# A change to a kernel

A Trainium2 kernel in raw Bass. Each change is traced through the code before it is run; then its result is given, and at the end why.

## The inputs

From the reference program:

~~~python
kernel_name = 'mk_adaln_d1_jaxref_r2_35e9e3'
~~~

The reference program's inputs, by name, type and shape:

~~~text
L0_attn_x: float32 [4, 2048, 512]
L0_attn_Wq: float32 [512, 512]
L0_attn_bq: float32 [512]
L0_attn_Wk: float32 [512, 512]
L0_attn_bk: float32 [512]
L0_attn_Wv: float32 [512, 512]
L0_attn_bv: float32 [512]
L0_attn_Wo: float32 [512, 512]
L0_attn_bo: float32 [512]
L0_ffn_weight: float32 [512, 512]
L0_ffn_bias: float32 [512]
L0_c: float32 [4, 512]
L0_wmod: float32 [512, 3072]
~~~

## The kernel

This version passes the check below. Parts that the changes do not touch are left out, as marked.

~~~python
from contextlib import ExitStack
import concourse.bass as bass
from concourse import mybir
def adaln_block(nc, x, wq, wk, wv, wo, wffn, wmod, c_t, bq_t, bk_t, bv_t, bo, bffn, out):
    f32 = mybir.dt.float32
    f32r = mybir.dt.float32r
    fp8 = mybir.dt.float8e4
    ALU = mybir.AluOpType
    ACT = mybir.ActivationFunctionType
    AX = mybir.AxisListType.X
    P = 128
    NB, S, D = x.shape
    KB = D // P
    TT = 4
    CT = TT * P
    CB = S // CT
    NCH = NB * CB
    BLK = 32
    NBLK = D // BLK
# ... lines 20 to 24 left out
    LN_EXP_SET = "natural_log_exp_and_others"
    GELU_SET = "gelu_apprx_tanh_and_others"
    K_, V_, Q_ = range(3)
# ... lines 28 to 37 left out
    with ctx:
        def sb(name, shape, dt=f32):
            return ctx.enter_context(nc.sbuf_tensor(name, shape, dt))
        def sem(name):
            return ctx.enter_context(nc.semaphore(name))
        w_hi = sb("w_hi", [P, 3, KB, D], f32r)
        w_lo = sb("w_lo", [P, 3, KB, D], f32r)
# ... lines 45 to 52 left out
        u_hi, u_lo = hu_hi[:, 1], hu_lo[:, 1]
        ek = sb("ek", [P, CT])
        eq = sb("eq", [P, CT])
        q_ring = sb("q_ring", [P, CB, KB, CT])
        ltb = sb("ltb", [P, 4, CT])
        lt = ltb[:, 0:2]
        tb = ltb[:, 2:4]
        xb = sb("xb", [P, 2, D])
        h2 = sb("h2", [P, 2, D])
        y8 = sb("y8", [P, 2, D], fp8)
        xd_hi = sb("xd_hi", [P, 2, KB, P], f32r)
        xd_lo = sb("xd_lo", [P, 2, KB, P], f32r)
        ysc = sb("ysc", [P, D])
        rows = sb("rows", [P, 5, D])
        ident = sb("ident", [P, P])
        sel = sb("sel", [64, P], f32r)
        bo_rows = sb("bo_rows", [64, D], f32r)
        sa_hl = sb("sa_hl", [P, KB, 2, NB], f32r)
# ... lines 71 to 90 left out
        na = sb("na", [P, KB])
# ... lines 92 to 95 left out
        amax = sb("amax", [P, TT, NBLK])
        s64 = sb("s64", [P, TT, NBLK])
        r64 = sb("r64", [P, TT, NBLK])
        qkv_ps = [ctx.enter_context(nc.psum_tensor(f"qkv_ps{i}", [P, CT], f32)) for i in range(3)]
        ta_ps = [ctx.enter_context(nc.psum_tensor(f"ta_ps{i}", [P, CT], f32)) for i in range(2)]
        tx_ps = ctx.enter_context(nc.psum_tensor("tx_ps", [P, CT], f32))
# ... lines 102 to 107 stand in the diff
        w_ld = [sem(f"w_ld{i}") for i in range(3)]
        wmod_ld = [sem(f"wmod_ld{i}") for i in range(6)]
        wffn_ld, bo_ld, bf_ld = sem("wffn_ld"), sem("bo_ld"), sem("bf_ld")
        xb_ld = [sem(f"xb_ld{i}") for i in range(2)]
        rows_st = sem("rows_st")
# ... lines 113 to 120 stand in the diff
        sta_ok = sem("sta_ok")
        rsa_ok = sem("rsa_ok")
        xn_ok = sem("xn_ok")
        ca_ok = sem("ca_ok")
        t_done = sem("t_done")
        hhi_ok, hlo_ok = sem("hhi_ok"), sem("hlo_ok")
        mm_done = sem("mm_done")
        ek_e, eq_e = sem("ek_e"), sem("eq_e")
        k_ok, v_ok, q_ok = sem("k_ok"), sem("v_ok"), sem("q_ok")
        kv_s = sem("kv_s")
        x_ok, ln_ok, r0_ok, t_ok, u_ok, uhi_ok = map(
            sem, ("x_ok", "ln_ok", "r0_ok", "t_ok", "u_ok", "uhi_ok"))
        gelu_ok, gg_ok = sem("gelu_ok"), sem("gg_ok")
        stb_ok = sem("stb_ok")
        rsb_ok = sem("rsb_ok")
        qn = sem("qn")
        xd_ok, x2b_ok, xhi_ok = map(sem, ("xd_ok", "x2b_ok", "xhi_ok"))
        START = 1
        r1_ok, ulo_ok, o_done, x2_ok, xt_done, xlo_ok, f_done, y_ok, fin_ok = from_start = [
            sem(s) for s in ("r1_ok", "ulo_ok", "o_done", "x2_ok", "xt_done", "xlo_ok", "f_done", "y_ok", "fin_ok")]
        block = ctx.enter_context(nc.Block())
# ... lines 142 to 148 stand in the diff
        @block.sync
        def _(sp):
            def load_xa(j):
                wait_apart(sp, t_done, KB * (j + 1))
                sp.dma_start(xa[:, :, :], x_v[(j + 1) & (NCH - 1)]).then_inc(xa_ld, 16)
            def load_xb(i, t):
                sp.wait_ge(x2_ok, START + (TT * i + t - 1 if t >= 2 else TT * i))
                sp.dma_start(xb[:, t % 2, :], x_v[i][:, t, :]).then_inc(xb_ld[t % 2], 16)
            def store(i, t, gs):
                sp.wait_ge(fin_ok, START + TT * i + t + 1)
                sp.dma_start(out_v[i][:, t, :], xg[:, gs, t, :]).then_inc(out_st[t], 16)
# ... lines 160 to 192 left out
            with nc.sync.Fori(1, NB) as n:
                load_rows(n - 1)
                with nc.sync.Fori(0, CB) as c:
                    j = n * CB + c
                    i = j - CB
                    load_xa(j)
                    for t in range(TT):
                        load_xb(i, t)
# ... lines 201 to 212 stand in the diff
                load_xb(i + 1, 3)
                store(i, 3, slot(i))
            for t in range(TT):
                store(NCH - 1, t, slot(NCH - 1))
            for t in range(TT):
                sp.wait_ge(out_st[t], 16 * (START + NCH))
        @block.tensor
        def _(pe):
            def product(psum, parts, start=True, stop=True):
                for m, (a, b) in enumerate(parts):
                    last = pe.matmul(psum, a, b, start=start and m == 0, stop=stop and m == len(parts) - 1)
# ... lines 224 to 226 left out
            def transpose_a(j, kb):
# ... lines 228 to 231 left out
                for t in range(TT):
                    last = pe.transpose(ta_ps[kb % 2][:, t * P:(t + 1) * P], xa[:, t, kb * P:(kb + 1) * P], ident[:, :])
                last.then_inc(t_done, 1)
            def qkv(j, fb, which, hs=0):
# ... lines 236 to 238 left out
                for kb in range(KB):
# ... lines 240 to 242 left out
                    last = product(qkv_ps[which][:, :], split3(w_hi[:, which, kb, f], w_lo[:, which, kb, f],
# ... lines 244 to 246 left out
            def attn_out(i, t, banks):
                if t == 0:
                    pe.wait_ge(uhi_ok, KB * (i + 1))
                    pe.wait_ge(ulo_ok, START + KB * (i + 1))
                k = slice(t * P, (t + 1) * P)
                product(banks[t][:, :],
                        [p for kb in range(KB) for p in split3(u_hi[:, kb, k], u_lo[:, kb, k],
                                                               wo_hi[:, kb, :], wo_lo[:, kb, :])]
                        + [(sel[:, :], bo_rows[:, :])]).then_inc(o_done, 1)
            def transpose_x(i, t):
                pe.wait_ge(xd_ok, TT * i + t + 1)
                pe.wait_ge(xlo_ok, START + TT * i + t)
                for kb in range(KB):
                    last = pe.transpose(tx_ps[:, kb * P:(kb + 1) * P], h2[:, t % 2, kb * P:(kb + 1) * P], ident[:, :])
                last.then_inc(xt_done, 1)
# ... lines 262 to 267 left out
            def mod_row(psum, wm):
                for kb in range(KB):
                    last = pe.matmul(psum[0:NB, :], st[:, kb, :], wm[:, kb, :], start=kb == 0, stop=kb == KB - 1)
                return last
            def row_to_columns(m):
                for ob in range(KB):
                    col = (m * KB + ob) * NB
                    last = pe.transpose(tx_ps[:, col:col + NB], h2[0:NB, m, ob * P:(ob + 1) * P], ident[0:NB, 0:NB])
                last.then_inc(col_ok, 1)
# ... lines 277 to 284 stand in the diff
            pe.wait_ge(silu_v, 3)
            pe.wait_ge(wmod_ld[1], 16)
            mod_row(o_ps[0], q_ring[:, 3]).then_inc(casa_ok, 1)
            pe.wait_ge(ident_ok, 2)
            transpose_a(0, 0)
            transpose_a(0, 1)
            pe.wait_ge(casa_cp, 1)
# ... lines 292 to 296 left out
            for fb in range(KB):
                for which in (K_, V_, Q_):
                    if fb == 0:
                        pe.wait_ge(w_hi_ok, which + 1)
                        pe.wait_ge(w_lo_ok, which + 1)
                    if fb == KB - 1 and which == Q_:
                        transpose_a(1, 2)
                        transpose_a(1, 3)
                    qkv(0, fb, which)
                    if fb == 0 and which == K_:
                        pe.wait_ge(casa_cp, 2)
                        row_to_columns(1)
# ... lines 309 to 325 stand in the diff
            pe.wait_ge(row_cp, KB)
            for kb in range(KB):
                if kb == 3:
                    pe.wait_ge(wd_lo_ok, 1)
                for t in range(TT):
                    last = pe.transpose(WD_BANKS[kb][:, t * P:(t + 1) * P], g[:, t, kb * P:(kb + 1) * P], ident[:, :])
                last.then_inc(wd_t, 1)
# ... lines 333 to 347 left out
            with nc.tensor.Fori(1, NB) as n:
                with nc.tensor.Fori(0, CB) as c:
# ... lines 350 to 357 left out
                    def ffn_(t):
                        if t < 2:
                            pe.wait_ge(gelu_ok, TT * i + t + 3)
                        else:
                            pe.wait_ge(y_ok, START + TT * i + t - 1)
                        ffn(i, t)
                    for fb in range(2):
                        for which in (K_, V_, Q_):
                            qkv(j, fb, which)
# ... lines 367 to 378 stand in the diff
                    qkv(j, 3, Q_)
                    transpose_a(j + 1, 0)
                    transpose_a(j + 1, 1)
# ... lines 382 to 384 left out
                    transpose_a(j + 1, 3)
                    ffn_(3)
            pe.wait_ge(k_ok, KB * NCH)
# ... lines 388 to 411 stand in the diff
                act.wait_ge(t_done, KB * j + kb + 1)
                if kb == 0:
                    if free is not None:
                        act.wait_ge(mm_done, free)
                    act.wait_ge(ca_ok, j + 1)
                nc.scalar.activation(hu_hi[:, hs, kb, :], ta_ps[kb % 2][:, :], ACT.Identity,
                                     scale=ca_cur[:, kb:kb + 1]).then_inc(hhi_ok, 1)
            def exp_of(j, fb, which):
# ... lines 420 to 430 left out
                nc.scalar.activation(e[:, :], e[:, :], ACT.Identity, bias=1.0, scale=-1.0).then_inc(done, 1)
            def log_x(i, c, fb):
                act.wait_ge(x_ok, KB * i + fb + 1)
                act.wait_ge(r1_ok, START + (KB * i + fb - 1 if fb else KB * i))
                nc.scalar.activation(lt[:, fb % 2, :], q_ring[:, c, fb, :], ACT.Ln, bias=1.0).then_inc(ln_ok, 1)
# ... lines 436 to 447 stand in the diff
                act.wait_ge(out_st[t], 16 * (START + stored))
                nc.scalar.activation(xg[:, gs, t, :], bank[:, :], ACT.Gelu_apprx_tanh).then_inc(gelu_ok, 1)
            def xd_high(i, t):
                act.wait_ge(xt_done, START + TT * i + t + 1)
                act.wait_ge(f_done, START + (TT * i + t - 1 if t else TT * i))
                nc.scalar.activation(xd_hi[:, t % 2, :, :].rearrange(flat), tx_ps[:, :],
                                     ACT.Identity).then_inc(xhi_ok, 1)
# ... lines 455 to 486 left out
            with nc.scalar.Fori(1, NB) as n:
                act.wait_ge(bcur_ok, n + 1)
                with nc.scalar.Fori(0, CB) as c:
# ... lines 490 to 504 left out
                    exp_of(j, 1, K_)
                    u_high(i, 3, n - 1)
                    exp_of(j, 1, Q_)
                    nc.scalar.preload_act_table_set(GELU_SET)
                    for t in range(TT):
                        gelu(i, t, 1, o_ps[t % 2], i)
                    nc.scalar.preload_act_table_set(LN_EXP_SET)
# ... lines 512 to 519 stand in the diff
                    h_high(j + 1, 1)
# ... lines 521 to 531 stand in the diff
            for fb in range(2):
                first_recip(i, fb)
            u_high(i, 0, NB - 1)
            log_x(i, 0, 2)
            first_recip(i, 2)
            u_high(i, 1, NB - 1)
            log_x(i, 0, 3)
# ... lines 539 to 567 stand in the diff
                wait_apart(pool, sta_ok, 5 * (j + 1))
# ... lines 569 to 577 stand in the diff
                    pool.wait_ge(rows_ld, 16 * (n + 1))
                wait_apart(pool, gelu_ok, TT * i + t + 1)
                nc.gpsimd.tensor_tensor(xg[:, gs, t, :], xg[:, gs, t, :], rows[:, GA, :], ALU.mult).then_inc(gg_ok, 1)
            def rstd_b(i, t):
                s = TT * i + t
                wait_apart(pool, stb_ok, 2 * s + 2)
                nc.gpsimd.tensor_scalar(veb[:, t:t + 1], mvb[:, t, 1:2], LN_EPS, None, ALU.add).then_inc(rsb_ok, 1)
                pool.wait_ge(rsb_ok, 2 * s + 1)
                nc.gpsimd.tensor_tensor(rsb[:, t:t + 1], veb[:, t:t + 1], mhalf[:, 0:1], ALU.pow).then_inc(rsb_ok, 1)
            def dequant(i, t):
                s = TT * i + t
                wait_apart(pool, qn, 6 * s + 6)
                nc.gpsimd.tensor_tensor(h2[:, t % 2, :].rearrange("p (b e) -> p b e", e=BLK),
                                        y8[:, t % 2, :].rearrange("p (b e) -> p b e", e=BLK),
                                        s64[:, t, :].unsqueeze(2).to_broadcast([P, NBLK, BLK]),
                                        ALU.mult).then_inc(xd_ok, 1)
            def add_bias(i, t, gs):
                wait_apart(pool, qn, 6 * (TT * i + t) + 6)
                nc.gpsimd.tensor_tensor(xg[:, gs, t, :], xg[:, gs, t, :], rows[:, GBB, :], ALU.add).then_inc(x2b_ok, 1)
            def final(i, t, gs):
                s = TT * i + t
                pool.wait_ge(y_ok, START + s + 1)
                wait_apart(pool, x2b_ok, s + 1)
                nc.gpsimd.tensor_tensor(xg[:, gs, t, :], xg[:, gs, t, :], ysc[:, :], ALU.add).then_inc(fin_ok, 1)
# ... lines 602 to 611 left out
            rstd_a(0)
            rstd_a(1)
            with nc.gpsimd.Fori(1, CB) as j:
                rstd_a(j + 1)
            with nc.gpsimd.Fori(1, NB) as n:
                with nc.gpsimd.Fori(0, CB) as c:
                    j = n * CB + c
# ... lines 619 to 684 stand in the diff
                dve.wait_ge(xa_ld, 16 * (j + 1))
                for t in range(TT):
                    last = nc.vector.bn_stats(st6a[:, t, :], xa[:, t, :])
                last.then_inc(sta_ok, 1)
# ... lines 689 to 691 left out
            def norm_a(j):
                dve.wait_ge(rsa_ok, 2 * (j + 1))
                dve.wait_ge(sta_ok, 5 * (j + 1))
                for t in range(TT):
                    nc.vector.tensor_scalar(xa[:, t, :], xa[:, t, :], mva[:, t, 0:1], rsa[:, t:t + 1],
                                            ALU.subtract, ALU.mult).then_inc(xn_ok, 1)
# ... lines 698 to 701 left out
            def h_low(j, kb, hs=0):
                dve.wait_ge(hhi_ok, KB * j + kb + 1)
                nc.vector.scalar_tensor_tensor(out=hu_lo[:, hs, kb, :], in0=ta_ps[kb % 2][:, :], scalar=ca_cur[:, kb:kb + 1],
                                               in1=hu_hi[:, hs, kb, :].bitcast(f32), op0=ALU.mult,
                                               op1=ALU.subtract).then_inc(hlo_ok, 1)
            def k_of(j, fb, c):
                dve.wait_ge(ek_e, 3 * (KB * j + fb) + 3)
                nc.vector.scalar_tensor_tensor(out=ek[:, :], in0=qkv_ps[K_][:, :], scalar=b_cur[:, BK1, fb:fb + 1],
                                               in1=ek[:, :], op0=ALU.add, op1=ALU.max,
                                               accum_out=k_acc[:, fb, bass.ds(c, 1)]).then_inc(k_ok, 1)
            def v_of(j, fb, c):
                dve.wait_ge(mm_done, 3 * (KB * j + fb) + 2)
                dve.wait_ge(k_ok, KB * j + fb + 1)
                nc.vector.scalar_tensor_tensor(out=ek[:, :], in0=qkv_ps[V_][:, :], scalar=b_cur[:, BV, fb:fb + 1],
                                               in1=ek[:, :], op0=ALU.add, op1=ALU.mult,
                                               accum_out=kv_acc[:, fb, bass.ds(c, 1)]).then_inc(v_ok, 1)
            def q_of(j, fb, c, i=None):
                dve.wait_ge(eq_e, 3 * (KB * j + fb) + 3)
                if i is not None:
                    dve.wait_ge(u_ok, KB * i + fb + 1)
                nc.vector.scalar_tensor_tensor(out=q_ring[:, c, fb, :], in0=qkv_ps[Q_][:, :],
                                               scalar=b_cur[:, BQ1, fb:fb + 1], in1=eq[:, :],
                                               op0=ALU.add, op1=ALU.max).then_inc(q_ok, 1)
            def batch_sums(n):
# ... lines 726 to 736 left out
                nc.vector.scalar_tensor_tensor(out=na[:, :], in0=kv[:, :], scalar=-1.0, in1=rk[:, :],
                                               op0=ALU.mult, op1=ALU.mult).then_inc(kv_s, 1)
            def x_of(i, c, fb):
# ... lines 740 to 788 stand in the diff
                dve.wait_ge(xhi_ok, TT * i + t + 1)
                nc.vector.tensor_tensor(xd_lo[:, t % 2, :, :].rearrange(flat), tx_ps[:, :],
                                        xd_hi[:, t % 2, :, :].rearrange(flat).bitcast(f32),
                                        ALU.subtract).then_inc(xlo_ok, 1)
            def y_of(i, t):
                dve.wait_ge(f_done, START + TT * i + t + 1)
                dve.wait_ge(fin_ok, START + TT * i + t)
                nc.vector.tensor_tensor(ysc[:, :], o_ps[t % 2][:, :], rows[:, GB, :], ALU.mult).then_inc(y_ok, 1)
# ... lines 797 to 831 left out
            nc.vector.tensor_copy(h2[0:NB, 1, :], o_ps[1][0:NB, :]).then_inc(casa_cp, 1)
            h_low(0, 2)
            h_low(0, 3)
            w_low(1)
            dve.wait_ge(col_ok, 2)
            sa_ps = tx_ps[:, KB * NB:2 * KB * NB].rearrange("p (k n) -> p k n", n=NB)
            nc.vector.tensor_copy(sa_hl[:, :, 0, :], sa_ps).then_inc(sa_ok, 1)
# ... lines 839 to 847 stand in the diff
            dve.wait_ge(bias_cp, 3)
            for m, dst in ((K_, BK), (V_, BV), (Q_, BQ)):
                nc.vector.tensor_tensor(b_all[:, :, dst, :], sum_ps[:, m, 0], b_all[:, :, dst, :], ALU.add).then_inc(bias_cp, 1)
            dve.wait_ge(bias_cp, 6)
            for src, dst in ((BK, BK1), (BQ, BQ1)):
                nc.vector.tensor_scalar(b_all[:, :, dst, :], b_all[:, :, src, :], 1.0, None,
                                        ALU.add).then_inc(bias_cp, 1)
# ... lines 855 to 926 left out
            with nc.vector.Fori(1, NB) as n:
# ... lines 928 to 930 left out
                with nc.vector.Fori(0, CB) as c:
# ... lines 932 to 938 left out
                    u_low(i, 0)
                    newton(i, c, 2)
                    v_of(j, 0, c)
                    u_low(i, 1)
                    newton(i, c, 3)
                    q_of(j, 0, c, i)
                    u_low(i, 2)
# ... lines 946 to 980 stand in the diff
            dve.wait_ge(kv_s, 6 * NB)
            i = NCH - CB
            for fb in range(KB):
                x_of(i, 0, fb)
            newton(i, 0, 0)
            newton(i, 0, 1)
            u_low(i, 0)
            newton(i, 0, 2)
            u_low(i, 1)
            newton(i, 0, 3)
# ... lines 991 to 1036 stand in the diff
           L0_attn_bo, L0_ffn_weight, L0_ffn_bias, L0_c, L0_wmod):
    import numpy as np
    import concourse.bacc as bacc
    from concourse.bass_utils import run_bass_kernel_spmd
# ... lines 1041 to 1056 left out
~~~

## The check

Each version is built for the chip and then run in the instruction-level simulator with its race detector on. The run must end, and the outputs must be finite and agree with the reference within bounds. A version can fail by a data race, a semaphore race, a deadlock, NaN or inf, wrong values, a read of memory that it has not written, or a refusal by the build. The simulator fills memory that was never written with NaN and refuses most reads of bytes that still belong to an earlier tile.

## Change 1, to the kernel above

~~~diff
--- before.py
+++ after.py
@@ -102,6 +102,8 @@
         o_ps = [ctx.enter_context(nc.psum_tensor(f"o_ps{i}", [P, D], f32)) for i in range(2)]
         WD_BANKS = [tx_ps, *o_ps, tx_ps]
         OUT_BANKS = [*qkv_ps, ta_ps[0]]
+        SAW_BANKS = [*o_ps, tx_ps]
+        SAW_ROOM = (h2[:, 0], h2[:, 1], ysc)
         MOD_ROWS = (GA, GB, SB, CB1)
         MOD_ROOM = ((2, q_ring[:, 1]), (5, q_ring[:, 2]), (3, ltb), (4, q_ring[:, 1]))
         c_ld, braw_ld, xa_ld, wo_ld, rows_ld = map(sem, ("c_ld", "braw_ld", "xa_ld", "wo_ld", "rows_ld"))
@@ -113,8 +115,8 @@
         out_st = [sem(f"out_st{i}") for i in range(TT)]
         mhalf_ok, ident_ok, silu_e, silu_v, w_hi_ok, w_lo_ok = map(
             sem, ("mhalf_ok", "ident_ok", "silu_e", "silu_v", "w_hi_ok", "w_lo_ok"))
-        casa_ok, casa_cp, col_ok, ca1_ok, sa_ok, bias_ok, bias_cp, bcur_ok = map(
-            sem, ("casa_ok", "casa_cp", "col_ok", "ca1_ok", "sa_ok", "bias_ok", "bias_cp", "bcur_ok"))
+        casa_ok, casa_cp, col_ok, ca1_ok, sa_ok, saw_ok, saw_cp, bias_ok, bias_cp, bcur_ok = map(
+            sem, ("casa_ok", "casa_cp", "col_ok", "ca1_ok", "sa_ok", "saw_ok", "saw_cp", "bias_ok", "bias_cp", "bcur_ok"))
         row_ok, row_cp, row_st, rows_fin, wd_q, wd_t, wd_hi_ok, wd_lo_ok, wo_hi_ok, wo_lo_ok, bo_hi_ok, bo_lo_ok, sel_ok = map(
             sem, ("row_ok", "row_cp", "row_st", "rows_fin", "wd_q", "wd_t", "wd_hi_ok", "wd_lo_ok", "wo_hi_ok", "wo_lo_ok",
                   "bo_hi_ok", "bo_lo_ok", "sel_ok"))
@@ -142,7 +144,7 @@
         slot = lambda j: j & 1
         flat = "p k t -> p (k t)"
         passed = {e: sem(f"passed_{name}") for name, e in
-                  (("sp", nc.sync), ("pool", nc.gpsimd), ("dve", nc.vector))}
+                  (("sp", nc.sync), ("pool", nc.gpsimd), ("dve", nc.vector), ("act", nc.scalar))}
         def wait_apart(eng, s, value):
             eng.wait_ge(s, value)
             eng.sem_inc(passed[eng], 1)
@@ -201,12 +203,14 @@
                     for t in range(TT):
                         store(i, t, 1)
             load_rows(NB - 1)
-            for t in range(TT):
-                load_xb(NCH - CB, t)
+            load_xb(NCH - CB, 0)
+            load_xb(NCH - CB, 1)
+            load_xb(NCH - CB, 2)
+            load_xb(NCH - CB, 3)
             with nc.sync.Fori(NCH - CB, NCH - 1) as i:
                 load_xb(i + 1, 0)
+                store(i, 0, slot(i))
                 load_xb(i + 1, 1)
-                store(i, 0, slot(i))
                 store(i, 1, slot(i))
                 store(i, 2, slot(i))
                 load_xb(i + 1, 2)
@@ -277,8 +281,6 @@
             def late_row(m):
                 grp, room = MOD_ROOM[m]
                 pe.wait_ge(wmod_ld[grp], 16)
-                if m == 1:
-                    pe.wait_ge(bias_cp, 6)
                 if m >= 2:
                     pe.wait_ge(row_cp, m - 1)
                 mod_row(o_ps[m % 2], room).then_inc(row_ok, 1)
@@ -309,17 +311,23 @@
                 if fb == 0:
                     pe.wait_ge(sa_ok, 2)
                     for which in range(3):
+                        for kb in range(KB):
+                            pe.matmul(SAW_BANKS[which][0:2 * NB, :], sa_hl[:, kb].rearrange("p h n -> p (h n)"),
+                                      w_hi[:, which, kb, :], start=kb == 0, stop=False)
+                            last = pe.matmul(SAW_BANKS[which][0:NB, :], sa_hl[:, kb, 0, :], w_lo[:, which, kb, :],
+                                             start=False, stop=kb == KB - 1)
+                        last.then_inc(saw_ok, 1)
+                    for which in range(3):
+                        pe.wait_ge(saw_cp, which + 1)
                         for ob in range(KB):
-                            f = slice(ob * P, (ob + 1) * P)
                             col = (which * KB + ob) * 2 * NB
-                            for kb in range(KB):
-                                pe.matmul(o_ps[1][:, col:col + 2 * NB], w_hi[:, which, kb, f],
-                                          sa_hl[:, kb].rearrange("p h n -> p (h n)"), start=kb == 0, stop=False)
-                                last = pe.matmul(o_ps[1][:, col:col + NB], w_lo[:, which, kb, f], sa_hl[:, kb, 0, :],
-                                                 start=False, stop=kb == KB - 1)
+                            last = pe.transpose(ta_ps[0][:, col:col + 2 * NB],
+                                                SAW_ROOM[which][0:2 * NB, ob * P:(ob + 1) * P],
+                                                ident[0:2 * NB, 0:2 * NB])
                     last.then_inc(bias_ok, 1)
                 late_row(fb)
                 if fb == KB - 2:
+                    pe.wait_ge(bias_cp, 6)
                     transpose_a(1, 0)
                     transpose_a(1, 1)
             pe.wait_ge(wd_q, 5 * TT)
@@ -367,12 +375,12 @@
                     for t in range(TT):
                         attn(t)
                     qkv(j, 2, K_)
+                    transpose_x(i, 0)
                     qkv(j, 2, V_)
-                    transpose_x(i, 0)
                     qkv(j, 2, Q_)
-                    qkv(j, 3, K_)
                     transpose_x(i, 1)
                     ffn_(0)
+                    qkv(j, 3, K_)
                     ffn_(1)
                     transpose_x(i, 2)
                     qkv(j, 3, V_)
@@ -388,24 +396,36 @@
             pe.wait_ge(v_ok, KB * NCH)
             pe.wait_ge(q_ok, KB * NCH)
             pe.wait_ge(hlo_ok, KB * (NCH + 1))
-            for t in range(TT):
-                attn_out(NCH - CB, t, OUT_BANKS)
+            def out(i, t):
+                if not (isinstance(i, int) and i == NCH - CB):
+                    pe.wait_ge(gelu_ok, TT * (i - 1) + t + 1)
+                attn_out(i, t, OUT_BANKS)
             def back(i, t):
                 pe.wait_ge(y_ok, START + (TT * i + t - 1))
                 ffn(i, t)
+            out(NCH - CB, 0)
+            out(NCH - CB, 1)
+            transpose_x(NCH - CB, 0)
             with nc.tensor.Fori(NCH - CB, NCH - 1) as i:
-                for t in range(3):
-                    transpose_x(i, t)
-                    back(i, t)
+                out(i, 2)
+                back(i, 0)
+                out(i, 3)
+                transpose_x(i, 1)
+                back(i, 1)
+                transpose_x(i, 2)
+                back(i, 2)
+                out(i + 1, 0)
                 transpose_x(i, 3)
-                for t in range(TT):
-                    pe.wait_ge(gelu_ok, TT * i + t + 1)
-                    attn_out(i + 1, t, OUT_BANKS)
-                    if t == 0:
-                        back(i, 3)
-            for t in range(TT):
-                transpose_x(NCH - 1, t)
-                back(NCH - 1, t)
+                out(i + 1, 1)
+                back(i, 3)
+                transpose_x(i + 1, 0)
+            i = NCH - 1
+            out(i, 2)
+            back(i, 0)
+            out(i, 3)
+            for t in range(1, TT):
+                transpose_x(i, t)
+                back(i, t)
         @block.scalar
         def _(act):
             def h_high(j, kb, hs=0, free=None):
@@ -436,12 +456,13 @@
             def first_recip(i, fb):
                 act.wait_ge(ln_ok, KB * i + fb + 1)
                 nc.scalar.activation(lt[:, fb % 2, :], lt[:, fb % 2, :], ACT.Exp, scale=-1.0).then_inc(r0_ok, 1)
-            def u_high(i, fb, n):
-                act.wait_ge(u_ok, KB * i + fb + 1)
+            def u_high(i, fb, n, u=None):
+                u = tb[:, fb % 2, :] if u is None else u
                 if fb == 0:
                     act.wait_ge(o_done, START + TT * i)
                     act.wait_ge(kv_s, 6 * (n + 1))
-                nc.scalar.activation(u_hi[:, fb, :], tb[:, fb % 2, :], ACT.Identity,
+                wait_apart(act, u_ok, KB * i + fb + 1)
+                nc.scalar.activation(u_hi[:, fb, :], u, ACT.Identity,
                                      scale=na[:, fb:fb + 1]).then_inc(uhi_ok, 1)
             def gelu(i, t, gs, bank, stored):
                 act.wait_ge(o_done, START + TT * i + t + 1)
@@ -512,8 +533,8 @@
                     exp_of(j, 2, K_)
                     xd_high(i, 0)
                     exp_of(j, 2, Q_)
+                    xd_high(i, 1)
                     exp_of(j, 3, K_)
-                    xd_high(i, 1)
                     xd_high(i, 2)
                     exp_of(j, 3, Q_)
                     h_high(j + 1, 0, 0, 3 * KB * (j + 1))
@@ -521,11 +542,8 @@
                     xd_high(i, 3)
                     h_high(j + 1, 2)
                     h_high(j + 1, 3)
-            def gelus(i):
-                nc.scalar.preload_act_table_set(GELU_SET)
-                for t in range(TT):
-                    gelu(i, t, slot(i), OUT_BANKS[t], i - 1)
-                nc.scalar.preload_act_table_set(LN_EXP_SET)
+            def gelu_(i, t):
+                gelu(i, t, slot(i), OUT_BANKS[t], i - 1)
             i = NCH - CB
             for fb in range(2):
                 log_x(i, 0, fb)
@@ -539,29 +557,38 @@
             first_recip(i, 3)
             u_high(i, 2, NB - 1)
             u_high(i, 3, NB - 1)
+            nc.scalar.preload_act_table_set(GELU_SET)
             act.wait_ge(t_done, KB * (NCH + 1))
-            gelus(i)
+            gelu_(i, 0)
+            gelu_(i, 1)
             with nc.scalar.Fori(0, CB - 1) as c:
                 i = c + (NCH - CB)
+                gelu_(i, 2)
+                xd_high(i, 0)
+                gelu_(i, 3)
+                nc.scalar.preload_act_table_set(LN_EXP_SET)
                 log_x(i + 1, c + 1, 0)
                 log_x(i + 1, c + 1, 1)
                 first_recip(i + 1, 0)
                 first_recip(i + 1, 1)
-                xd_high(i, 0)
-                u_high(i + 1, 0, NB - 1)
+                xd_high(i, 1)
                 log_x(i + 1, c + 1, 2)
+                log_x(i + 1, c + 1, 3)
                 first_recip(i + 1, 2)
-                xd_high(i, 1)
-                u_high(i + 1, 1, NB - 1)
-                log_x(i + 1, c + 1, 3)
                 first_recip(i + 1, 3)
-                u_high(i + 1, 2, NB - 1)
                 xd_high(i, 2)
-                u_high(i + 1, 3, NB - 1)
+                for fb in range(KB):
+                    u_high(i + 1, fb, NB - 1, q_ring[:, c + 1, fb, :])
+                nc.scalar.preload_act_table_set(GELU_SET)
+                gelu_(i + 1, 0)
                 xd_high(i, 3)
-                gelus(i + 1)
-            for t in range(TT):
-                xd_high(NCH - 1, t)
+                gelu_(i + 1, 1)
+            i = NCH - 1
+            gelu_(i, 2)
+            xd_high(i, 0)
+            gelu_(i, 3)
+            for t in range(1, TT):
+                xd_high(i, t)
         @block.gpsimd
         def _(pool):
             def rstd_a(j):
@@ -569,9 +596,10 @@
                 nc.gpsimd.tensor_scalar(vea[:, :], mva[:, :, 1], LN_EPS, None, ALU.add).then_inc(rsa_ok, 1)
                 pool.wait_ge(rsa_ok, 2 * j + 1)
                 nc.gpsimd.tensor_tensor(rsa[:, :], vea[:, :], mhalf[:, :], ALU.pow).then_inc(rsa_ok, 1)
-            def u_of(i, c, fb):
+            def u_of(i, c, fb, u=None):
+                u = tb[:, fb % 2, :] if u is None else u
                 wait_apart(pool, r1_ok, START + KB * i + fb + 1)
-                nc.gpsimd.tensor_tensor(tb[:, fb % 2, :], q_ring[:, c, fb, :], tb[:, fb % 2, :],
+                nc.gpsimd.tensor_tensor(u, q_ring[:, c, fb, :], tb[:, fb % 2, :],
                                         ALU.mult).then_inc(u_ok, 1)
             def gate(i, t, n, gs):
                 if t == 0:
@@ -619,66 +647,80 @@
                     i = j - CB
                     for fb in range(KB):
                         u_of(i, c, fb)
+                    rstd_a(j + 1)
                     gate(i, 0, n - 1, 1)
+                    gate(i, 1, n - 1, 1)
                     rstd_b(i, 0)
-                    gate(i, 1, n - 1, 1)
+                    gate(i, 2, n - 1, 1)
                     rstd_b(i, 1)
-                    gate(i, 2, n - 1, 1)
+                    gate(i, 3, n - 1, 1)
                     dequant(i, 0)
                     rstd_b(i, 2)
-                    gate(i, 3, n - 1, 1)
+                    add_bias(i, 0, 1)
                     dequant(i, 1)
-                    add_bias(i, 0, 1)
                     rstd_b(i, 3)
                     add_bias(i, 1, 1)
+                    final(i, 0, 1)
                     dequant(i, 2)
                     add_bias(i, 2, 1)
+                    final(i, 1, 1)
                     dequant(i, 3)
-                    final(i, 0, 1)
-                    rstd_a(j + 1)
                     add_bias(i, 3, 1)
-                    final(i, 1, 1)
                     final(i, 2, 1)
                     final(i, 3, 1)
             i = NCH - CB
             for fb in range(KB):
                 u_of(i, 0, fb)
-            def gates(i):
-                gate(i, 0, NB - 1, slot(i))
-                gate(i, 1, NB - 1, slot(i))
-                rstd_b(i, 0)
-                gate(i, 2, NB - 1, slot(i))
-                rstd_b(i, 1)
-                gate(i, 3, NB - 1, slot(i))
-                rstd_b(i, 2)
-                rstd_b(i, 3)
-            gates(i)
+            def gate_(i, t):
+                gate(i, t, NB - 1, slot(i))
+            gate_(i, 0)
+            gate_(i, 1)
+            rstd_b(i, 0)
+            dequant(i, 0)
+            rstd_b(i, 1)
             with nc.gpsimd.Fori(0, CB - 1) as c:
                 i = c + (NCH - CB)
                 gs = slot(i)
-                dequant(i, 0)
-                u_of(i + 1, c + 1, 0)
+                gate_(i, 2)
+                add_bias(i, 0, gs)
+                rstd_b(i, 2)
+                gate_(i, 3)
                 dequant(i, 1)
-                u_of(i + 1, c + 1, 1)
-                add_bias(i, 0, gs)
-                u_of(i + 1, c + 1, 2)
+                final(i, 0, gs)
+                rstd_b(i, 3)
+                add_bias(i, 1, gs)
                 dequant(i, 2)
-                u_of(i + 1, c + 1, 3)
-                add_bias(i, 1, gs)
-                dequant(i, 3)
-                final(i, 0, gs)
+                for fb in range(2):
+                    u_of(i + 1, c + 1, fb, q_ring[:, c + 1, fb, :])
                 add_bias(i, 2, gs)
                 final(i, 1, gs)
+                for fb in range(2, KB):
+                    u_of(i + 1, c + 1, fb, q_ring[:, c + 1, fb, :])
+                final(i, 2, gs)
+                dequant(i, 3)
+                gate_(i + 1, 0)
                 add_bias(i, 3, gs)
-                final(i, 2, gs)
+                rstd_b(i + 1, 0)
+                gate_(i + 1, 1)
+                dequant(i + 1, 0)
+                rstd_b(i + 1, 1)
                 final(i, 3, gs)
-                gates(i + 1)
             i, gs = NCH - 1, slot(NCH - 1)
-            for t in range(TT):
-                dequant(i, t)
-                add_bias(i, t, gs)
-            for t in range(TT):
-                final(i, t, gs)
+            gate_(i, 2)
+            add_bias(i, 0, gs)
+            rstd_b(i, 2)
+            gate_(i, 3)
+            dequant(i, 1)
+            final(i, 0, gs)
+            rstd_b(i, 3)
+            add_bias(i, 1, gs)
+            dequant(i, 2)
+            add_bias(i, 2, gs)
+            final(i, 1, gs)
+            dequant(i, 3)
+            add_bias(i, 3, gs)
+            final(i, 2, gs)
+            final(i, 3, gs)
         @block.vector
         def _(dve):
             def stats_a(j):
@@ -740,49 +782,63 @@
                 dve.wait_ge(q_ok, KB * i + fb + 1)
                 nc.vector.tensor_scalar(q_ring[:, c, fb, :], q_ring[:, c, fb, :], kse[:, fb:fb + 1], X_CAP,
                                         ALU.mult, ALU.min).then_inc(x_ok, 1)
+            def newton_a(i, c, fb, freed):
+                dve.wait_ge(r0_ok, KB * i + fb + 1)
+                dve.wait_ge(*freed)
+                nc.vector.scalar_tensor_tensor(out=tb[:, fb % 2, :], in0=q_ring[:, c, fb, :], scalar=1.0,
+                                               in1=lt[:, fb % 2, :], op0=ALU.add, op1=ALU.mult).then_inc(t_ok, 1)
+            def newton_b(i, fb):
+                dve.wait_ge(t_ok, KB * i + fb + 1)
+                nc.vector.scalar_tensor_tensor(out=tb[:, fb % 2, :], in0=tb[:, fb % 2, :], scalar=2.0,
+                                               in1=lt[:, fb % 2, :], op0=ALU.subtract, op1=ALU.mult).then_inc(r1_ok, 1)
             def newton(i, c, fb):
                 s = KB * i + fb
-                dve.wait_ge(r0_ok, s + 1)
-                dve.wait_ge(ulo_ok, START + (s - 1 if fb else s))
-                nc.vector.scalar_tensor_tensor(out=tb[:, fb % 2, :], in0=q_ring[:, c, fb, :], scalar=1.0,
-                                               in1=lt[:, fb % 2, :], op0=ALU.add, op1=ALU.mult).then_inc(t_ok, 1)
-                dve.wait_ge(t_ok, s + 1)
-                nc.vector.scalar_tensor_tensor(out=tb[:, fb % 2, :], in0=tb[:, fb % 2, :], scalar=2.0,
-                                               in1=lt[:, fb % 2, :], op0=ALU.subtract, op1=ALU.mult).then_inc(r1_ok, 1)
-            def u_low(i, fb):
+                newton_a(i, c, fb, (ulo_ok, START + (s - 1 if fb else s)))
+                newton_b(i, fb)
+            def u_low(i, fb, u=None):
+                u = tb[:, fb % 2, :] if u is None else u
                 dve.wait_ge(uhi_ok, KB * i + fb + 1)
-                nc.vector.scalar_tensor_tensor(out=u_lo[:, fb, :], in0=tb[:, fb % 2, :], scalar=na[:, fb:fb + 1],
+                nc.vector.scalar_tensor_tensor(out=u_lo[:, fb, :], in0=u, scalar=na[:, fb:fb + 1],
                                                in1=u_hi[:, fb, :].bitcast(f32), op0=ALU.mult,
                                                op1=ALU.subtract).then_inc(ulo_ok, 1)
-            def x2_of(i, t, gs):
-                s = TT * i + t
-                dve.wait_ge(gg_ok, s + 1)
+            def x2_add(i, t, gs=1):
+                dve.wait_ge(gg_ok, TT * i + t + 1)
                 dve.wait_ge(xb_ld[t % 2], 32 * i + 16 * (t // 2 + 1))
                 nc.vector.tensor_tensor(xg[:, gs, t, :], xg[:, gs, t, :], xb[:, t % 2, :], ALU.add).then_inc(x2_ok, 1)
-                wait_apart(dve, x2_ok, START + s + 1)
+            def x2_stats(i, t, gs=1):
+                wait_apart(dve, x2_ok, START + TT * i + t + 1)
                 nc.vector.bn_stats(st6b[:, t, :], xg[:, gs, t, :]).then_inc(stb_ok, 1)
-                wait_apart(dve, stb_ok, 2 * s + 1)
+            def x2_aggr(i, t):
+                wait_apart(dve, stb_ok, 2 * (TT * i + t) + 1)
                 nc.vector.bn_aggr(mvb[:, t, :], st6b[:, t, :]).then_inc(stb_ok, 1)
-            def quantise(i, t, gs):
+            def h_blocks(t):
+                return h2[:, t % 2, :].rearrange("p (b e) -> p b e", e=BLK)
+            def q_centre(i, t, gs=1):
                 s = TT * i + t
                 dve.wait_ge(stb_ok, 2 * s + 2)
                 dve.wait_ge(xt_done, START + (s - 1 if t else s))
                 nc.vector.scalar_tensor_tensor(out=h2[:, t % 2, :], in0=xg[:, gs, t, :], scalar=mvb[:, t, 0:1],
                                                in1=rows[:, CB1, :], op0=ALU.subtract, op1=ALU.mult).then_inc(qn, 1)
+            def q_adaln(i, t):
+                s = TT * i + t
                 dve.wait_ge(rsb_ok, 2 * s + 2)
                 dve.wait_ge(qn, 6 * s + 1)
                 nc.vector.scalar_tensor_tensor(out=h2[:, t % 2, :], in0=h2[:, t % 2, :], scalar=rsb[:, t:t + 1],
                                                in1=rows[:, SB, :], op0=ALU.mult, op1=ALU.add).then_inc(qn, 1)
-                dve.wait_ge(qn, 6 * s + 2)
-                hb = h2[:, t % 2, :].rearrange("p (b e) -> p b e", e=BLK)
-                nc.vector.tensor_reduce(amax[:, t, :], hb, AX, ALU.max, apply_absolute_value=True).then_inc(qn, 1)
-                dve.wait_ge(qn, 6 * s + 3)
+            def q_amax(i, t):
+                dve.wait_ge(qn, 6 * (TT * i + t) + 2)
+                nc.vector.tensor_reduce(amax[:, t, :], h_blocks(t), AX, ALU.max,
+                                        apply_absolute_value=True).then_inc(qn, 1)
+            def q_scale(i, t):
+                dve.wait_ge(qn, 6 * (TT * i + t) + 3)
                 nc.vector.tensor_scalar(s64[:, t, :], amax[:, t, :], AMAX_TO_S64, S64_MIN, ALU.mult,
                                         ALU.max).then_inc(qn, 1)
-                dve.wait_ge(qn, 6 * s + 4)
+            def q_recip(i, t):
+                dve.wait_ge(qn, 6 * (TT * i + t) + 4)
                 nc.vector.reciprocal(r64[:, t, :], s64[:, t, :]).then_inc(qn, 1)
-                wait_apart(dve, qn, 6 * s + 5)
-                nc.vector.tensor_tensor(y8[:, t % 2, :].rearrange("p (b e) -> p b e", e=BLK), hb,
+            def q_grid(i, t):
+                wait_apart(dve, qn, 6 * (TT * i + t) + 5)
+                nc.vector.tensor_tensor(y8[:, t % 2, :].rearrange("p (b e) -> p b e", e=BLK), h_blocks(t),
                                         r64[:, t, :].unsqueeze(2).to_broadcast([P, NBLK, BLK]), ALU.mult,
                                         saturate=False).then_inc(qn, 1)
             def xd_low(i, t):
@@ -839,9 +895,12 @@
             dve.wait_ge(sa_ok, 1)
             nc.vector.tensor_tensor(sa_hl[:, :, 1, :], sa_ps, sa_hl[:, :, 0, :].bitcast(f32), ALU.subtract).then_inc(sa_ok, 1)
             w_low(2)
+            for which in range(3):
+                dve.wait_ge(saw_ok, which + 1)
+                nc.vector.tensor_copy(SAW_ROOM[which][0:2 * NB, :], SAW_BANKS[which][0:2 * NB, :]).then_inc(saw_cp, 1)
             dve.wait_ge(bias_ok, 1)
             dve.wait_ge(braw_ld, 48)
-            sum_ps = o_ps[1][:, 0:3 * KB * 2 * NB].rearrange("p (w k h n) -> p w h n k", w=3, k=KB, h=2)
+            sum_ps = ta_ps[0][:, 0:3 * KB * 2 * NB].rearrange("p (w k h n) -> p w h n k", w=3, k=KB, h=2)
             for m, dst in ((K_, BK), (V_, BV), (Q_, BQ)):
                 nc.vector.tensor_tensor(b_all[:, :, dst, :], sum_ps[:, m, 1], b_raw[:, m, :].unsqueeze(1).to_broadcast([P, NB, KB]),
                                         ALU.add).then_inc(bias_cp, 1)
@@ -946,35 +1005,63 @@
                     k_of(j, 1, c)
                     u_low(i, 3)
                     v_of(j, 1, c)
-                    q_of(j, 1, c, i)
-                    dve.wait_ge(rows_ld, 16 * n)
-                    x2_of(i, 0, 1)
-                    x2_of(i, 1, 1)
-                    quantise(i, 0, 1)
-                    x2_of(i, 2, 1)
-                    quantise(i, 1, 1)
-                    k_of(j, 2, c)
-                    x2_of(i, 3, 1)
-                    v_of(j, 2, c)
-                    xd_low(i, 0)
-                    q_of(j, 2, c, i)
-                    quantise(i, 2, 1)
-                    k_of(j, 3, c)
-                    xd_low(i, 1)
-                    quantise(i, 3, 1)
-                    y_of(i, 0)
                     stats_a(j + 1)
                     ca_now(j + 1)
+                    q_of(j, 1, c, i)
+                    norm_a(j + 1)
+                    dve.wait_ge(rows_ld, 16 * n)
+                    x2_add(i, 0)
+                    x2_stats(i, 0)
+                    x2_aggr(i, 0)
+                    q_centre(i, 0)
+                    x2_add(i, 1)
+                    q_adaln(i, 0)
+                    x2_stats(i, 1)
+                    q_amax(i, 0)
+                    x2_aggr(i, 1)
+                    q_scale(i, 0)
+                    q_recip(i, 0)
+                    x2_add(i, 2)
+                    q_grid(i, 0)
+                    x2_stats(i, 2)
+                    q_centre(i, 1)
+                    x2_aggr(i, 2)
+                    k_of(j, 2, c)
+                    q_adaln(i, 1)
+                    x2_add(i, 3)
+                    q_amax(i, 1)
+                    x2_stats(i, 3)
+                    q_scale(i, 1)
+                    v_of(j, 2, c)
+                    q_recip(i, 1)
+                    xd_low(i, 0)
+                    q_grid(i, 1)
+                    x2_aggr(i, 3)
+                    q_centre(i, 2)
+                    q_of(j, 2, c, i)
+                    q_adaln(i, 2)
+                    xd_low(i, 1)
+                    q_amax(i, 2)
+                    y_of(i, 0)
+                    q_scale(i, 2)
+                    q_centre(i, 3)
+                    q_recip(i, 2)
+                    k_of(j, 3, c)
+                    q_grid(i, 2)
+                    q_adaln(i, 3)
                     y_of(i, 1)
+                    q_amax(i, 3)
+                    v_of(j, 3, c)
+                    q_scale(i, 3)
                     xd_low(i, 2)
-                    v_of(j, 3, c)
-                    norm_a(j + 1)
+                    q_recip(i, 3)
                     q_of(j, 3, c, i)
+                    q_grid(i, 3)
                     h_low(j + 1, 0)
                     h_low(j + 1, 1)
                     xd_low(i, 3)
+                    h_low(j + 1, 2)
                     y_of(i, 2)
-                    h_low(j + 1, 2)
                     h_low(j + 1, 3)
                     y_of(i, 3)
             batch_sums(NB - 1)
@@ -991,46 +1078,107 @@
             u_low(i, 2)
             u_low(i, 3)
             dve.wait_ge(rows_ld, 16 * NB)
-            for t in range(TT):
-                x2_of(i, t, slot(i))
+            def x2_whole(i, t):
+                x2_add(i, t, slot(i))
+                x2_stats(i, t, slot(i))
+                x2_aggr(i, t)
+            def quantise(i, t):
+                q_centre(i, t, slot(i))
+                q_adaln(i, t)
+                q_amax(i, t)
+                q_scale(i, t)
+                q_recip(i, t)
+                q_grid(i, t)
+            def newton_a_(m, c, fb):
+                newton_a(m, c, fb, (u_ok, KB * m + fb - 1) if fb >= 2 else (u_ok, KB * m))
+            x2_whole(i, 0)
+            quantise(i, 0)
+            x2_whole(i, 1)
             with nc.vector.Fori(0, CB - 1) as c:
                 i = c + (NCH - CB)
-                gs = slot(i)
-                quantise(i, 0, gs)
-                for fb in range(KB):
-                    x_of(i + 1, c + 1, fb)
-                newton(i + 1, c + 1, 0)
-                quantise(i, 1, gs)
-                newton(i + 1, c + 1, 1)
+                m, cm, gs = i + 1, c + 1, slot(i)
+                q_centre(i, 1, gs)
                 xd_low(i, 0)
-                u_low(i + 1, 0)
-                newton(i + 1, c + 1, 2)
+                x2_add(i, 2, gs)
+                q_adaln(i, 1)
+                x2_stats(i, 2, gs)
+                q_amax(i, 1)
+                x_of(m, cm, 0)
+                q_scale(i, 1)
+                x2_aggr(i, 2)
+                q_recip(i, 1)
+                x_of(m, cm, 1)
+                q_grid(i, 1)
+                x_of(m, cm, 2)
+                x_of(m, cm, 3)
+                y_of(i, 0)
+                q_centre(i, 2, gs)
+                x2_add(i, 3, gs)
+                q_adaln(i, 2)
+                x2_stats(i, 3, gs)
+                q_amax(i, 2)
                 xd_low(i, 1)
-                quantise(i, 2, gs)
-                y_of(i, 0)
-                u_low(i + 1, 1)
-                newton(i + 1, c + 1, 3)
-                u_low(i + 1, 2)
-                quantise(i, 3, gs)
+                q_scale(i, 2)
+                x2_aggr(i, 3)
+                q_recip(i, 2)
+                newton_a_(m, cm, 0)
+                q_grid(i, 2)
+                newton_b(m, 0)
+                newton_a_(m, cm, 1)
                 y_of(i, 1)
+                newton_b(m, 1)
+                q_centre(i, 3, gs)
+                newton_a_(m, cm, 2)
                 xd_low(i, 2)
-                u_low(i + 1, 3)
+                newton_b(m, 2)
+                newton_a_(m, cm, 3)
+                q_adaln(i, 3)
+                newton_b(m, 3)
+                u_low(m, 0, q_ring[:, cm, 0, :])
+                u_low(m, 1, q_ring[:, cm, 1, :])
+                q_amax(i, 3)
+                u_low(m, 2, q_ring[:, cm, 2, :])
+                q_scale(i, 3)
+                u_low(m, 3, q_ring[:, cm, 3, :])
+                q_recip(i, 3)
+                y_of(i, 2)
+                q_grid(i, 3)
+                x2_whole(m, 0)
                 xd_low(i, 3)
-                y_of(i, 2)
+                quantise(m, 0)
+                x2_whole(m, 1)
                 y_of(i, 3)
-                for t in range(TT):
-                    x2_of(i + 1, t, slot(i + 1))
             i, gs = NCH - 1, slot(NCH - 1)
-            quantise(i, 0, gs)
-            quantise(i, 1, gs)
+            q_centre(i, 1, gs)
             xd_low(i, 0)
-            quantise(i, 2, gs)
+            x2_add(i, 2, gs)
+            q_adaln(i, 1)
+            x2_stats(i, 2, gs)
+            q_amax(i, 1)
+            x2_aggr(i, 2)
+            q_scale(i, 1)
+            q_recip(i, 1)
+            q_grid(i, 1)
+            y_of(i, 0)
+            q_centre(i, 2, gs)
+            x2_add(i, 3, gs)
+            q_adaln(i, 2)
+            x2_stats(i, 3, gs)
+            q_amax(i, 2)
             xd_low(i, 1)
-            y_of(i, 0)
-            quantise(i, 3, gs)
+            q_scale(i, 2)
+            x2_aggr(i, 3)
+            q_recip(i, 2)
+            q_grid(i, 2)
+            q_centre(i, 3, gs)
             y_of(i, 1)
+            q_adaln(i, 3)
             xd_low(i, 2)
+            q_amax(i, 3)
+            q_scale(i, 3)
             y_of(i, 2)
+            q_recip(i, 3)
+            q_grid(i, 3)
             xd_low(i, 3)
             y_of(i, 3)
 def kernel(L0_attn_x, L0_attn_Wq, L0_attn_bq, L0_attn_Wk, L0_attn_bk, L0_attn_Wv, L0_attn_bv, L0_attn_Wo,
~~~

### Trace

1. Hunks in order.
 - Names: `SAW_BANKS = [*o_ps, tx_ps]`, `SAW_ROOM = (h2[:, 0], h2[:, 1], ysc)`; semaphores `saw_ok`, `saw_cp`; `passed` gains "act".
 - SP: last batch's `load_xb` unrolled; `store(i, 0)` moved before `load_xb(i + 1, 1)`.
 - PE prologue: bias product now has `sa_hl` stationary and `w_hi` moving, into three banks, then transposes into `ta_ps[0]`; the `bias_cp` 6 wait moves from `late_row(1)` to before `transpose_a(1, 0)`.
 - PE steady loop: `transpose_x(i, 0)` and `ffn_(0)` reordered. PE tail rewritten.
 - ACT: `u_high` takes `u`; the tail is interleaved.
 - Pool: `u_of` takes `u`; `rstd_a(j + 1)` and `final` move; the tail is interleaved.
 - DVE: `saw_cp` copies, `sum_ps` in `ta_ps[0]`, split helpers, both loops reordered.

2. Prologue shapes. `sa_hl[:, kb]` is [P, 2, NB], flattened to a [128, 2·NB] stationary; `w_hi[:, which, kb, :]` is [128, D] f32r. `row_to_columns` addresses D/P = KB blocks, and KB=4 (`last` at `KB - 1` = 3, `flat` into a CT=512 bank), so D=512: one 2 KiB bank. The first matmul, start at kb 0, covers rows 0:2NB; the second, start False, adds to 0:NB. Rows h=0 get hi·(w_hi+w_lo), rows h=1 lo·w_hi. Transposed: column (which·KB+ob)·2NB + h·NB + n, matching "p (w k h n)". The total is 24·NB columns, within 512 for NB up to 21. All f32r operands match the former ones with roles exchanged.

3. Are the three banks free? `o_ps[0]`: `casa_ok` row 0 copied under `casa_cp`; `o_ps[1]` under `casa_cp` 2, waited on before `row_to_columns(1)`. `tx_ps`: holds `row_to_columns` output; `sa_ok` 2 follows both reads of `sa_ps`, and ca columns were read by DVE earlier or by an omitted line. Since `dve.wait_ge(col_ok, 2)` comes after the ca part in naming, any ca read precedes it on DVE only if left-out lines put it there; the hhi values depend on ca. Former code wrote `o_ps[1]` here; its row copies are ordered too.

4. Rooms. `h2[0:NB, 0]` and `h2[0:NB, 1]` were read by `row_to_columns(0)` and `(1)`, counted by `col_ok` 2, which DVE waits for before `sa_ps`. So DVE overwriting `h2` is ordered. `ysc` is idle unless used by omitted staging. After: h2/ysc are read by PE transposes ending in `bias_ok`, which DVE waits for. `late_row` results are copied by left-out lines into some room; these follow the `bias_ok` wait if on DVE. PE writes `ta_ps[0]` after `saw_cp`; what of its readers? DVE `h_low(0, 2)` on `ta_ps[0]` precedes the `saw_cp` copies in DVE order, with `w_low(1)`, `sa_hl` between, and DVE reads complete in FIFO. ACT `h_high(0, 2)` precedes `h_low(0, 2)` through `hhi_ok`. The PE sequence before: `transpose_a(0, 2)` wrote it, and `transpose_a(1, 2)`, `(1, 3)` occur in `qkv(0, 3, Q_)` at fb = KB−1.

5. Order of `transpose_a(1, 0)`: at fb = KB−2 = 2, after bias at fb 0. It writes `ta_ps[0]`, which holds the sums; `bias_cp` 6 is waited first. DVE increments 3 then 3 before the `dve.wait_ge(bias_cp, 6)`; sums are read by the first six. Good. DVE `m` in the second group reads `sum_ps[:, m, 0]` too, included.

6. Does the removed wait in `late_row(1)` matter? It protected `o_ps[1]` holding sums. Now `o_ps[1]` holds SAW row 1, copied before `saw_cp` 2, which PE waits for at fb 0 before transposes. `late_row(0)` uses `o_ps[0]`, under `saw_cp` 1. `tx_ps` is reused by WD_BANKS later, after `saw_cp` 3. Closed.

7. Prologue deadlock? PE waits `saw_cp` 1 after all three `saw_ok`. DVE copies come after `w_low(2)`. PE at fb 0 needs `w_lo_ok` 3 for `qkv(0, 0, Q_)`, before this block; DVE `w_low(2)` does not wait on the block. DVE then waits `bias_ok`, supplied by PE with no other wait. `ident` rows 0:2NB are ready under `ident_ok` 2. Closed.

8. Steady PE against DVE, ACT. PE: `qkv(2,K)`, `transpose_x 0`, `qkv(2,V)`, `qkv(2,Q)`, `transpose_x 1`, `ffn 0`, `qkv(3,K)`, `ffn 1`, `transpose_x 2`, `qkv(3,V)`. `transpose_x(i, 0)` needs `xd_ok` from Pool `dequant(0)`, needing DVE `q_grid(0)`; DVE reaches that before `k_of(2)`. Pool before it: `rstd_a(j+1)` needs `stats_a(j+1)`, which DVE issues before `q_of(1)`; its load needs `t_done` 4(j+1), the transposes of xa for j, done the prior trip. Then gates 0-3 need gelu 0-3, and those need `o_done` and `out_st`. `gelu(i, 2)` reuses `o_ps` or another bank as in the passing order. No DVE x2 is needed. Closed.
 - `v_of(2)` needs `mm_done` for V, after `transpose_x 0`: satisfied. `xd_low 0` needs ACT `xd_high 0`, after `exp_of(2, K)`; good. DVE `q_grid(1)` follows; `q_of(2)` needs ACT `exp_of(2, Q)` which needs PE `qkv(2,Q)`. PE `transpose_x 1` needs `dequant 1` from `q_grid(1)` and `xlo` 1. ACT `xd_high 1` then needs `f_done` for ffn 0, whose wait is `gelu_ok` i·4+3. `xd_low 1` at DVE after `q_adaln(2)`; `q_centre(2)` needs `xt_done` ≥ START+s−1 = transposes 0 and... with s=2: START+4i+1, tile 0. Good. `q_centre(3)` needs `xt` tile 1. `k_of(3)` needs `exp_of(3,K)`, after `xd_high 1`, and PE `qkv(3,K)` after `ffn 0`, which needs xd_low 1. Good. PE does `ffn 1` before `transpose_x 2`, needing `xhi` and `xlo` for 1. `y_of(0)` before: ffn 0 needs xlo 1? Only tile 0. Good. `y_of(1)` needs `fin_ok` tile 0: Pool `final(0)` after `rstd_b 3`, needing `x2_aggr(3)`; DVE does that earlier. Good.

9. `v_of(3)` needs PE `qkv(3,V)` after `transpose_x 2`: `dequant 2` needs `q_grid(2)`, before. Pool order before `dequant 2`: `final(0)` needs `y_ok` 1. Good; PE `transpose_x 2` also needs xlo tile 1. `xd_low 2` needs ACT `xd_high 2`, which needs `f_done` tile 1: done. PE then has `ffn_(2)` with `y_ok` tile 0 and transpose 3 at left-out lines; `exp_of(3,Q)` needs `qkv(3,Q)`, preceded by those. DVE `q_of(3)` comes before `q_grid(3)`. 382-384 are left out, but `transpose_x(i, 3)` lies past `qkv(j,3,Q_)`, so no cycle shows.

10. `qn` is one counter read as 6s+k, so every tile's six increments must be issued unmixed. Is that still so in the steady loop? Take tiles relative to s = 4i, base B = 24i.
 - Tile 0: centre B+1, adaln B+2, amax B+3, scale B+4, recip B+5, grid B+6, with only x2 work between.
 - Tile 1: B+7 to B+12, grid at B+12 before `q_centre(i, 2)`.
 - Tile 2: `q_centre(i, 2)` B+13, `q_adaln` B+14, `q_amax` B+15, `q_scale` B+16. The printed sequence then is `q_scale(i, 2)`, `q_centre(i, 3)`, `q_recip(i, 2)`, `k_of(j, 3, c)`, `q_grid(i, 2)`, `q_adaln(i, 3)`.
 - So `q_centre(i, 3)` makes B+17, `q_recip(i, 2)` B+18, `q_grid(i, 2)` B+19, `q_adaln(i, 3)` B+20. From there tile 3 is aligned again: amax B+21, scale B+22, recip B+23, grid B+24.

11. Which waits depend on the displaced counts?
 - `q_recip(i, 2)` waits 6s+4 = B+16, made by its `q_scale`: right.
 - `q_grid(i, 2)` waits `wait_apart(dve, qn, 6 * (TT * i + t) + 5)` = B+17. That is `q_centre(i, 3)`, not the reciprocal that writes `r64[:, 2, :]`. The intervening `k_of` waits on `ek_e`, which says nothing of the reciprocal. The Trainium skill's VectorE page says the drain does not make a same-engine read after write safe; it notes that one intervening op removed the stale read in measurement, but that is no ordering by semaphore.
 - Pool `dequant(i, 2)` waits `wait_apart(pool, qn, 6 * s + 6)` = B+18. That is `q_recip(i, 2)`. It then reads `y8[:, 0, :]`, which `q_grid(i, 2)` writes at B+19.

12. Can something else hold `dequant(i, 2)` behind `q_grid(i, 2)`? On Pool the predecessors are `rstd_b(i, 3)` (`stb_ok`, met at `x2_aggr(i, 3)`), `add_bias(i, 1, 1)` (`qn` B+12) and `final(i, 0, 1)` (`y_ok` of `y_of(i, 0)`, issued before `q_scale(i, 2)`). None follows the grid. On DVE, `q_grid(i, 2)` also sits behind `k_of(j, 3, c)`, which waits for the PE and three ACT steps, so Pool has room to pass first. Nor does anything keep `q_grid` from writing while `dequant` reads. Two engines touch `y8[:, 0]` unordered, in the first trip n=1, c=0 (i=0: Pool needs 18, grid makes 19).

13. Is it a semaphore race instead? All `qn` increments come from DVE in queue order, so each value has one source; the count is definite and merely names the wrong instruction.

14. The tail keeps its order: `q_recip(i, 2)`, `newton_a_`, `q_grid(i, 2)`, and only later `q_centre(i, 3, gs)`; tile 1 starts after `quantise(i, 0)`. `u_of` into `q_ring[:, c+1, fb]` reads and writes the same elements after `newton_b`; `newton_a_` for fb 2 waits `u_ok` KB·m+1, so `tb[:, 0]` is free. No count slips there.

15. Weighing: prologue and tail close on the printed lines. The steady loop's `q_centre(i, 3)` placed before `q_recip(i, 2)` shifts `qn` by one, leaving `r64` on DVE and, more plainly, `y8` between Pool and DVE unordered. The race detector should report that before stale values reach the outputs; a data race is forecast.

Verdict before the run: it fails with a data race (chance of passing: 4 in 100).

### Result

The version failed with a data race.

~~~text
RaceCondition: Single-core race (core 0)
READ(h2) without proper synchronization with prior op WRITE(h2) which is Pool instruction #42, but this READ is only synchronized with Pool instructions through #37.
Prior Instruction I-2528 :  PL TensorTensor out=[dt.float32@h2_set:[[1024, 128], [1, 512]]] in=[dt.float8e4@y8_set:[[1024, 128], [1, 512]], dt.float32@s64_set+32:[[64, 128], [1, 16], [0, 32]]] op=AluOpType.mult  update:S[xd_ok]++1
Current Instruction I-3706 : DVE TensorTensor out=[dt.float8e4@y8_set:[[1024, 128], [1, 512]]] in=[dt.float32@h2_set:[[1024, 128], [1, 512]], dt.float32@r64_set+32:[[64, 128], [1, 16], [0, 32]]] op=AluOpType.mult  update:S[qn]++1
~~~

## Trying a fix

Step 10 found it. I-2528 is `dequant(i, 2)`, released at B+18; I-3706, with `r64_set+32`, is `q_grid(i, 2)`, reading the `h2` half that Pool overwrites. The repair puts `q_centre(i, 3)` behind that grid, making counts B+17 and B+18 name reciprocal and grid; other printed `qn` sequences stay unmixed.

~~~diff
--- before.py
+++ after.py
@@ -1045,8 +1045,8 @@
                     y_of(i, 0)
                     q_scale(i, 2)
-                    q_centre(i, 3)
                     q_recip(i, 2)
                     k_of(j, 3, c)
                     q_grid(i, 2)
+                    q_centre(i, 3)
                     q_adaln(i, 3)
                     y_of(i, 1)
~~~

Tile 2 now makes B+13 to B+18 and tile 3 B+19 to B+24, so the waits of `q_grid` and `dequant` name their real producers. `q_centre(i, 3)` still waits only for the transposes of tiles 0 and 1, and nothing before it needs its result, so no cycle is added. The remaining risk is a second fault in the much reordered tail or prologue, hidden because the detector stopped here first; the printed counters close. Chance of passing: 88 in 100.

The patched version passed the check.

The run confirms that moving `q_centre(i, 3)` clears the reported race and leaves no fault that the check finds; the patched version was not run on a chip. This is a cure, since both waits now count their producers. It gives up the early place of `q_centre(i, 3)`, now behind `k_of(j, 3, c)`; placing `q_recip`, `q_grid` and `q_centre` all before `k_of` would also keep the order. "waits only for the transposes" is false: `q_centre(i, 3)` also waits for `stb_ok`, from `x2_aggr(i, 3)`.

## Why change 1 failed

A wait for a count holds back only behind the increments that it counts, and the code reads `qn` at the fixed values 6s+k. Before the change, each call of `quantise` issued its six increments together, so no step of the next tile could take a count that belonged to this one. A chip could be harmed: the Trainium skill's architecture page says engines synchronise only through semaphores, and here Pool may overwrite `h2` with stale `y8` times `s64`.

The trace in hindsight. The forecast was right. Steps 10 to 12 decided it: the shift by one in `qn` and the early release of `dequant(i, 2)` are recounted and hold. Steps 12 and 15 name `y8` as the memory between Pool and DVE; the same two instructions also meet on `h2`, which is what the message reports and the trace missed.

Step 8, "No DVE x2 is needed", is false of Pool before `dequant(i, 0)`: `rstd_b(i, 0)` and `rstd_b(i, 1)` wait for `stb_ok` from `x2_aggr`. Both aggregates precede `q_grid(i, 0)`, so no cycle follows. Step 9, "`dequant 2` needs `q_grid(2)`", is false: its count belongs to `q_recip(i, 2)`; step 11 corrects it. Step 10, "must be issued unmixed", is stricter than the rule: `q_adaln(i, 3)` waits for B+19 while its `q_centre(i, 3)` makes B+17, and that wait is safe.

Steps 8 and 9 also read `f_done` one tile too late: for t of 1 or more `xd_high(i, t)` waits for `START + TT * i + t - 1`, while `y_of` shows that tile t is done at `START + TT * i + t + 1`. So `xd_high(i, 1)` needs only the tiles of the chunk before, not `ffn 0`, and `xd_high(i, 2)` needs tile 0, not tile 1. Step 8 says both that `ffn 0` needs `xd_low 1` and "Only tile 0"; the waits of `ffn` are not printed. In step 9, "preceded by those" is false: `qkv(j, 3, Q_)` comes directly after `qkv(j, 3, V_)`, and the left-out lines 382 to 384 come after it. These slips ask for more than the printed code does, so the forecast is not affected.

Steps 3, 4, 8 and 9 rest partly on left-out lines, so step 15 says too much with "prologue and tail close on the printed lines". The `r64` wait of step 11 is also cured in the patched version, whose pass settles the deadlock doubts for the simulator.

To carry over. When split stages of several tiles are interleaved and share one counting semaphore with waits at fixed values such as 6s+k, list the increments in the new issue order and check that each wait value is reached only after the instruction it stands for has made its increment.
